# A change to a kernel

A Trainium2 kernel in raw Bass. Each change is traced through the code before it is run; then its result is given, and at the end why.

## The inputs

From the reference program:

~~~python
kernel_name = 'mk_flamingo_gated_d1_seqx_r4_ca9f71'
~~~

The reference program's inputs, by name, type and shape:

~~~text
x: float32 [4, 512, 256]
ctx_512: float32 [4, 1601, 128]
g_xattn: float32 [1]
g_ffn: float32 [1]
L0_xattn_Wk: float32 [256, 256]
L0_xattn_bk: float32 [256]
L0_xattn_Wq: float32 [256, 256]
L0_xattn_bq: float32 [256]
L0_xattn_Wv: float32 [256, 256]
L0_xattn_bv: float32 [256]
L0_xattn_Wck: float32 [128, 256]
L0_xattn_bck: float32 [256]
L0_xattn_Wcq: float32 [256, 256]
L0_xattn_bcq: float32 [256]
L0_xattn_Wcv: float32 [128, 256]
L0_xattn_bcv: float32 [256]
L0_xattn_Wp: float32 [256, 256]
L0_xattn_bp: float32 [256]
L0_ffn_sg: float32 [704, 256]
L0_ffn_su: float32 [704, 256]
L0_ffn_sd: float32 [256, 704]
L0_ffn_rg: float32 [7, 704, 256]
L0_ffn_ru: float32 [7, 704, 256]
L0_ffn_rd: float32 [7, 256, 704]
L0_ffn_wr: float32 [7, 256]
L0_ffn_rb: float32 [7]
~~~

## The kernel

This version passes the check below. Parts that the changes do not touch are left out, as marked.

~~~python
from contextlib import ExitStack
import numpy as np
import concourse.bass as bass
from concourse import mybir
F32 = mybir.dt.float32
BF16 = mybir.dt.bfloat16
U32 = mybir.dt.uint32
ACT = mybir.ActivationFunctionType
ALU = mybir.AluOpType
AX_X = mybir.AxisListType.X
P = 128
B, T, C = 4, 512, 256
TC, CC = 1601, 128
H, D = 16, 16
NB = 4
NS = NB + 2
NU = B * H
TT = T // P
NT = B * TT
# ... lines 20 to 22 left out
NE, I = 7, 704
# ... lines 24 to 27 left out
IT = len(CUTS)
WHOLE, REST = divmod(I, P)
SHARED_CUTS = [(i, min(P, I - i)) for i in range(0, I, P)]
assert len(SHARED_CUTS) == IT == WHOLE + 1 and 2 * REST == P
WE = 4 * I + IT * C
NTOK = B * T
# ... lines 34 to 38 left out
SCALE = float(D) ** -0.5
EPS = 1e-5
LOW = -1e30
KROWS = 6 * D
MROWS = 2
VW = 32
# ... lines 45 to 47 left out
MAX_PIECES = [("cross", qt, j) for qt in range(TT) for j in range(NCH)] + [("tail",), ("pair",), ("self", 2), ("self", 3)]
NMAX = len(MAX_PIECES)
X, Y = True, False
GROUPS = [[(X, 0, 0), (X, 1, 512)], [(X, 2, 0), (Y, 0, 512)], [(X, 3, 0), (X, 4, 512)], [(X, 5, 0), (Y, 1, 512)],
# ... lines 52 to 56 left out
NG = len(GROUPS)
# ... lines 58 to 60 left out
EXPS_BY = [2, 4, 6, NG]
MASKS_BY = [1, 2, 3, TT]
REST_CUTS = [(0, 172), (172, 342), (342, T)]
MASKED = [(0, 1), (1, 3), (2, 5), (3, 5)]
WHERE = {(c, kt): BUF_AT[BUFFER[g]] + c0 for g, grp in enumerate(GROUPS) for c, kt, c0 in grp}
NR = 4
VR = 2
CPAD = CT * P
KSIZE, QSIZE = (T + CPAD) // 2, T
HALF = NMAX // 2
MAXED = NMAX + HALF
LN_SUMS_AT, LN_STD_AT, LN_ROWS_AT = [15, 20, 20, 20], [10, 15, 15, 15], [8, 11, 11, 11]
def schedule():
    out = []
    for g in range(NG):
# ... lines 76 to 85 left out
            out.append(("values", 2))
    return out
PE_ORDER = schedule()
ENTRIES = [item for item in PE_ORDER if item[0] in ("max", "spare", "rows")]
RING = 3
# ... lines 91 to 109 stand in the diff
TURN_AHEAD = 4
PREP_CHUNKS = [(0, 401), (401, 801), (801, 1201), (1201, 1601)]
def width(cross, kt):
    return T if cross else T - kt * P
def program(nc, a):
    ctx = ExitStack()
    with ctx:
        def sb(name, shape, dt=F32):
            return ctx.enter_context(nc.sbuf_tensor(name, shape, dt))
        def sem(name):
            return ctx.enter_context(nc.semaphore(name))
# ... lines 121 to 126 stand in the diff
        x = sb("x", [P, NT, C])
        xnT = sb("xnT", [P, B, 2, T])
        yT = xnT[:, :, :, :].rearrange("p b k t -> p (b k) t")
        shared = sb("shared", [P, NT * C])
        xn = shared[:, :].rearrange("p (t c) -> p t c", t=NT)
        parts = [("values", NU * VT * D), ("big", B * TC), ("kst", (NR - 1) * KSIZE), ("qst", (NR - 1) * QSIZE),
                 ("vst", VR * VT * VW), ("wq", 6 * C), ("wck", C), ("wv", 2 * C), ("wcv", C), ("res", NB * 512)]
# ... lines 134 to 140 left out
        v_all = region("values").rearrange("p (u t d) -> p u t d", u=NU, t=VT)
# ... lines 142 to 163 left out
        work = sb("work", [P, 3 * 1024])
        cut = work[:, :].bitcast(BF16).rearrange("p (b i t) -> p b i t", b=NB, i=3)
        res = region("res").rearrange("p (b t) -> p b t", b=NB)
        last_at = place["wq"][0]
        assert last_at + KSIZE + QSIZE <= place["wv"][0]
        kst = [region("kst")[:, r * KSIZE:(r + 1) * KSIZE] for r in range(NR - 1)]
        qst = [region("qst")[:, r * QSIZE:(r + 1) * QSIZE] for r in range(NR - 1)]
# ... lines 171 to 173 left out
        qst = [q.bitcast(BF16).rearrange("p (i t) -> p i t", i=2) for q in qst]
        vst = region("vst").rearrange("p (r t w) -> p r t w", r=VR, t=VT)
        pr = big[:, 0:BUF_END]
        mx = sb("mx", [P, TT, NCH + 1])
        mneg = sb("mneg", [P, 2, TT])
# ... lines 179 to 186 stand in the diff
        lg, key, s1, s2 = [router[:, NT * E8 * i:NT * E8 * (i + 1)].rearrange("p (t e) -> p t e", t=NT)
                        for i in range(4)]
        logit_rows = wp[:, :, :].rearrange("p k c -> p (k c)")
        took = key
        m1 = sb("m1", [P, NT])
# ... lines 192 to 200 left out
        def rt(*shape):
# ... lines 202 to 204 left out
            assert rt_end[0] <= NE * WE
# ... lines 206 to 212 left out
        before, ones, slot_of, bounds, below, tile_no, tile_begin, token_no, spare_row = [
            rconst[:, c0:c1] for c0, c1 in ROUTE_AT]
# ... lines 215 to 239 left out
        sg = shared[:, 0:2 * T].rearrange("p (b t) -> p b t", b=2)
        hT = [work[:, :].rearrange("p (i t) -> p i t", i=IT),
              shared[:, 2 * T:2 * T + IT * T].rearrange("p (i t) -> p i t", i=IT)]
        xg = wp
        yt = bv
        xgT = work[:, 0:4 * P].rearrange("p (b k t) -> p b k t", b=2, k=2)
        gate_s = work[:, 4 * P:4 * P + I].rearrange("p (c i) -> p c i", c=2)
        hid = work[:, 4 * P + I:4 * P + 2 * I].rearrange("p (c i) -> p c i", c=2)
# ... lines 248 to 254 stand in the diff
                 "up2_mm silu2_done h2_done h_turned hT_ready down2_mm y_ready scattered based routed").split()
        S = {n: sem(n) for n in names}
        scr = [S[f"scr{i}"] for i in range(NS)]
        stack = [S[f"stack{i}"] for i in range(NR)]
        sequence = [S["x_first"], S["seq1"], S["seq2"], S["seq3"]]
# ... lines 260 to 263 left out
        def sequences(b0, b1):
            return (x[:, b0 * TT:b1 * TT, :], a["x"][b0 * T:b1 * T].rearrange("(t p) c -> p t c", p=P))
# ... lines 266 to 295 left out
        def mixed(some, others):
            return [p for _, p in sorted([((i + 0.5) / len(l), p) for l in (some, others) for i, p in enumerate(l)])]
        contexts = [mixed([("split", b, 3, hf, c0, c1) for hf in range(2) for c0, c1 in PREP_CHUNKS],
                          [("value", b, t) for t in range(TT, VT)]) for b in range(B)]
        own = [mixed([("split", b, t, hf, 0, T) for t in range(3) for hf in range(2)],
# ... lines 301 to 312 left out
        for n, p in enumerate(pieces):
# ... lines 314 to 317 left out
        LOAD_AFTER = [*range(5), *range(6, 6 + 2 * (len(later_loads) - 8), 2)]
        LOAD_AFTER += [max(SWITCH, LOAD_AFTER[-1]) + 6 + 2 * i for i in range(3)]
        def cut_slot(s):
            if s % NS < NB:
                return cut[:, s % NS, :, :]
            at = (0 if s >= SWITCH else B - 1) * TC + (s % NS - NB) * (3 * T // 2)
            return ctxT[:, at:at + 3 * T // 2].bitcast(BF16).rearrange("p (i t) -> p i t", i=3)
# ... lines 325 to 336 left out
        REST_OF_FIRST = min(n for n, p in enumerate(pieces) if p[0] == "split" and p[4] >= first_cols
# ... lines 338 to 344 left out
        assert len(BIAS_AT) == NT
        def scratch(b, t, hf, c0, c1):
            dst, at = ((q_parts, 0), (q_parts, T), (k_parts, 0), (k_parts, T))[t]
            u0 = b * H + hf * (H // 2)
            return dst[u0:u0 + H // 2, :, :, at + c0:at + c1].rearrange("u d i c -> (u d) i c")
# ... lines 350 to 352 left out
        def _(sp):
            for dst, src in first_loads:
                sp.dma_start(dst, src).then_inc(S["first_load"], 16)
            for dst, src in early_loads:
                sp.dma_start(dst, src).then_inc(S["early"], 16)
            dst, src = sequences(0, 1)
            sp.dma_start(dst, src).then_inc(S["x_first"], 16)
            for dst, src in weight_loads:
                sp.dma_start(dst, src).then_inc(S["loaded"], 16)
            RUNS = ((0, 48), (48, 80), (80, 96))
            def stack_load(u, r, run, q):
                d0, d1 = RUNS[run]
                n = (d1 - d0) // D
                if q:
                    dst = qst[r][d0:d1, :, :].rearrange("p i t -> p (i t)")
                    src = q_parts[bass.ds(u, 1), :, 0:n, :]
                else:
                    dst = kst[r][d0:d1, 0:T + TC]
                    src = k_parts[bass.ds(u, 1), :, 3 - n:3, :]
                sp.dma_start(dst, src.rearrange("a d i t -> (a i) d t")).then_inc(stack[r], 16)
            def stack_loads(u, r):
                for run in range(3):
                    stack_load(u, r, run, True)
                    stack_load(u, r, run, False)
            def rows_load(v, r):
                sp.wait_ge(S["rows_evac"], v + 1)
                sp.dma_start(qst[r][KROWS:KROWS + MROWS, :, :].rearrange("p i t -> p (i t)"), rowst[:, :]
                             ).then_inc(S["rows_ready"], 16)
            first_stacks = [(r, r, run, q) for r in range(NR - 1) for run in range(3) for q in (True, False)]
            for n, p in enumerate(pieces):
# ... lines 383 to 387 left out
                if i == 0:
                    for k in range(NS):
                        sp.wait_ge(scr[k], 16 * uses(k, FIRST))
                    sp.wait_ge(S["pool_chain"], 3 * NR)
                    sp.wait_ge(S["setup_done"], 1)
                if 0 <= i < len(first_stacks):
                    stack_load(*first_stacks[i])
                sp.wait_ge(S["split_done"], s + 1)
                sp.dma_start(scratch(b, t, hf, c0, c1), cut_slot(s)[:, :, 0:c1 - c0]).then_inc(scr[s % NS], 16)
                if s == ROWS_LOAD_AT:
                    rows_load(0, 0)
                if s == LOAD_AFTER[-3]:
                    for k in range(NB, NS):
                        sp.wait_ge(scr[k], 16 * uses(k, SWITCH))
                if s in LOAD_AFTER:
                    dst, src, landed = later_loads[LOAD_AFTER.index(s)]
                    sp.dma_start(dst, src).then_inc(landed, 16)
            sp.wait_ge(S["pool_chain"], 3 * NR + 1)
            stack_loads(NR - 1, NR - 1)
            for k in range(NS):
                sp.wait_ge(scr[k], 16 * uses(k, NSPLIT))
            rows_load(1, 1)
            def sums_store(v):
                sp.wait_ge(S["o_evac"], v + 1)
                sp.dma_start(o_parts[bass.ds(v, 1)].rearrange("a p t -> (a p) t"), osb).then_inc(S["o_written"], 16)
            def parts_load(j):
# ... lines 414 to 448 stand in the diff
            sp.wait_ge(S["routed"], 1)
            sp.dma_start(weights[:, NE - 1, :], a["experts"][NE - 1]).then_inc(S["routed_load"], 16)
            for b in range(B):
                sp.wait_ge(S["acc_done"], b + 1)
                sp.dma_start(a["out"][b * T:(b + 1) * T].rearrange("(t p) c -> p t c", p=P),
                             x[:, b * TT:(b + 1) * TT, :]).then_inc(S["based"], 16)
            sp.wait_ge(S["based"], 16 * B)
            sp.wait_ge(S["scattered"], 16 * NSLOT)
        @block.tensor
        def _(pe):
            def layer_turn(bank, b, k):
                for t in range(TT):
                    mm = pe.transpose(bank[:, t * P:(t + 1) * P], xn[:, b * TT + t, k * P:(k + 1) * P], ident[:, :])
                return mm
            def max_product(v, r, c, out):
                kind = MAX_PIECES[c][0]
# ... lines 465 to 467 left out
                if kind == "cross":
                    _, qt, j = MAX_PIECES[c]
                    mm = pe.matmul(out, qx[:, qt * P:(qt + 1) * P],
                                   ks[0:KROWS, T + j * CHUNK:T + (j + 1) * CHUNK], start=True, stop=True)
                elif kind == "tail":
                    for qt in range(TT):
                        mm = pe.matmul(out[:, qt * TAIL:(qt + 1) * TAIL], qx[:, qt * P:(qt + 1) * P],
                                       ks[0:KROWS, T + NCH * CHUNK:T + TC], start=True, stop=True)
                elif kind == "pair":
# ... lines 477 to 486 left out
            def bank_free(u, *item):
# ... lines 488 to 490 left out
                step = u if at >= 0 else u - 1
                if before[0] == "max":
                    n = step * NMAX + (before[1] + 1)
                    if not (isinstance(n, int) and n <= 0):
                        pe.wait_ge(S["max_red"], min(n, NU * NMAX - MAXED) if isinstance(n, int) else n)
                elif before[0] == "rows":
                    pe.wait_ge(S["rows_evac"], step + 2)
            def max_piece(u, r, c):
                bank_free(u, "max", c)
                v, piece, slot = (u + 1, c + HALF, r + 1) if c < HALF else (u + 2, c - HALF, r + 2)
                max_product(v, slot % NR, piece, bank_of("max", c)).then_inc(S["max_mm"], 1)
            def max_rows(v, out):
                pe.wait_ge(S["m_split"], v + 1)
                pe.matmul(out[0:MROWS * 2 * TT, 0:P], mparts[:, :, :, :].rearrange("q m i t -> q (m i t)"), identb[:, :],
                          start=True, stop=True).then_inc(S["rows_tr"], 1)
            pe.wait_ge(S["first_load"], FIRST_LOADS)
            for n, p in enumerate(pieces):
# ... lines 508 to 517 left out
                if p[0] == "max":
                    _, v, c = p
                    if v == 0 and c == 0:
                        pe.wait_ge(S["pool_chain"], 3 * NR)
# ... lines 522 to 525 left out
                elif p[0] == "turn":
                    if p[2] == 0:
                        pe.wait_ge(S["loaded"], LOADED)
                        pe.wait_ge(S["ln_done"], TT * (b + 1))
# ... lines 530 to 540 left out
                else:
# ... lines 542 to 546 left out
                    else:
                        k0 = (t - TT) * P
                        kn = min(P, TC - k0)
                        mm = pe.matmul(bk[0:kn, 0:C], ctxT[:, b * TC + k0:b * TC + k0 + kn], wcv[:, :],
                                       start=True, stop=True)
                mm.then_inc(S["prep_mm"], 1)
            def score(u, r, g, i):
# ... lines 554 to 557 left out
                if cross:
                    mm = pe.matmul(bk[:, 0:w], kst[r][0:KROWS + MROWS, T + kt * P:T + (kt + 1) * P],
                                   qst[r][0:KROWS + MROWS, 1, :], start=True, stop=True)
                else:
                    mm = pe.matmul(bk[:, o0:o0 + w], kst[r][0:KROWS + MROWS, kt * P:(kt + 1) * P],
                                   qst[r][0:KROWS + MROWS, 0, kt * P:T], start=True, stop=True)
                if i == len(GROUPS[g]) - 1:
                    mm.then_inc(S["qk_done"], 1)
            def values(u, r, phase):
                pe.wait_ge(S["exp_done"], u * NG + EXPS_BY[phase])
                pe.wait_ge(S["masked"], u * TT + MASKS_BY[phase])
                for n, (cross, kt) in enumerate(PHASES[phase]):
                    rest = cross and kt == CT - 1
                    kn = CTAIL if rest else P
                    first = 0 if cross else kt * P
                    for b0, b1, q in [(*c, q) for q, c in enumerate(REST_CUTS)] if rest else [(first, T, kt % 3 if cross else 3)]:
                        c0 = WHERE[cross, kt] + b0 - first
                        mm = pe.matmul(ps[32 * q:32 * q + VW, 6, b0:b1], vst[0:kn, r % VR, TT + kt if cross else kt, :],
# ... lines 576 to 582 stand in the diff
                        if item[2] == 0:
                            if g == 0:
                                pe.wait_ge(S["rows_ready"], u * 16 + 16)
                            if prev or g >= 2:
                                pe.wait_ge(S["exp_done"], u * NG + (g - 1))
                        score(u, r, g, item[2])
                    elif item[0] == "values" and item[1] == NPH - 1:
                        if prev:
                            values(u - 1, (r - 1) % NR, NPH - 1)
                    elif item[0] == "values":
                        if item[1] == 0:
                            pe.wait_ge(S["v_ready"], u + 1)
                            if prev:
                                pe.wait_ge(S["o_evac"], u)
                        values(u, r, item[1])
                    elif item[0] == "rows" and nxt:
                        bank_free(u, "rows")
                        max_rows(u + 1, bank_of("rows"))
                    elif item[0] == "max":
                        c = item[1]
                        if c < HALF and nxt:
                            max_piece(u, r, c)
                        elif c >= HALF and nxt2:
                            if c == HALF:
                                r2 = (r + 2) % NR
                                pe.wait_ge(stack[r2], (u + 2 - r2) * (96 // NR) + 96)
                            max_piece(u, r, c)
                if isinstance(u, int) and u == 1:
                    pe.wait_ge(S["pool_chain"], 3 * NR + 3)
            pe.wait_ge(S["prep_freed"], len(pieces))
            run_steps(pe, step)
            values(NU - 1, (NU - 1) % NR, NPH - 1)
            def logits():
                pe.wait_ge(S["wr_ready"], 1)
                pe.wait_ge(S["xn_freed"], 2 * B)
                for k in range(2):
                    for b in range(B):
                        mm = pe.matmul(ps7[VW * b:VW * (b + 1), :], wr_cols[:, k, :], xnT[:, b, k, :],
# ... lines 621 to 628 left out
            pe.wait_ge(S["max_red"], NU * NMAX - MAXED)
            pe.wait_ge(S["rows_evac"], NU)
            def project(b):
                pe.wait_ge(S["y_done"], 2 * b + 2)
                for t in range(b * TT, (b + 1) * TT):
                    bk = ps[:, 4 + t % 3, 0:C]
                    if t == 2:
                        pe.wait_ge(S["o_evac"], NU)
# ... lines 637 to 641 left out
            def turn_xn(b):
                pe.wait_ge(S["ln_done"], NT + TT * (b + 1))
# ... lines 644 to 649 left out
            def shared_up(tb, it0=0, it1=IT):
                for it in range(it0, it1):
                    k0 = tb * IT + it
                    if k0 >= 2:
                        pe.wait_ge(S["h_done"], k0 - 1)
                    elif k0 == 0:
                        pe.wait_ge(S["xn_freed"], 2)
                    for j, w0 in enumerate((it * P, I + REST + it * P) if it < WHOLE else (it * P,)):
                        for k in range(2):
                            mm = pe.matmul(ps[:, 2 * (k0 % 2) + j, :], wgus[:, k, w0:w0 + P],
# ... lines 660 to 738 left out
            shared_up(0, SPLIT_UP, IT)
# ... lines 740 to 774 left out
        def _(act):
# ... lines 776 to 792 left out
            def rows(v, out):
                act.wait_ge(S["rows_tr"], v + 1)
                if not (isinstance(v, int) and v == 0):
                    act.wait_ge(S["rows_ready"], v * 16)
                act.activation(rowst[:, :], out[0:MROWS * 2 * TT, 0:P], ACT.Copy).then_inc(S["rows_evac"], 1)
# ... lines 798 to 809 left out
                    act.wait_ge(S["masks_load"], MASKS)
                    act.activation(tg[:, :], gates[:, :], ACT.Tanh).then_inc(S["tanh_done"], 1)
            second_part(splits[-1])
            def sums_out(u):
                act.wait_ge(S["pv_done"], u * NPH)
# ... lines 815 to 821 stand in the diff
                        act.wait_ge(S["pv_done"], u * NPH)
                    if g == 6:
                        act.wait_ge(S["pv_done"], u * NPH + 2)
                    n = sum(width(c, kt) for c, kt, _ in GROUPS[g])
                    c0 = BUF_AT[BUFFER[g]]
                    act.activation(pr[:, c0:c0 + n],
                                   ps[:, 2 * (g % 2):2 * (g % 2) + 2, :].rearrange("p b n -> p (b n)")[:, 0:n],
                                   ACT.Exp, scale=SCALE).then_inc(S["exp_done"], 1)
                    if g == 1 and prev:
                        if isinstance(u, int) and u == 1:
                            for k in range(NB):
                                act.wait_ge(scr[k], 16 * uses(k, NSPLIT))
                        sums_out(u)
                    if g == 5 and nxt:
                        rows(u + 1, bank_of("rows"))
            for k in range(NB, NS):
                act.wait_ge(scr[k], 16 * uses(k, NSPLIT))
            run_steps(act, step)
            act.wait_ge(S["qk_done"], NU * NG)
            act.dma_start(weights[:, SHARED, :], a["experts"][SHARED]).then_inc(S["shared_load"], 16)
            sums_out(NU)
# ... lines 843 to 846 left out
            def shared_silu(tb, it0=0, it1=IT):
                for it, (i0, m) in [*enumerate(SHARED_CUTS)][it0:it1]:
                    k0 = tb * IT + it
                    act.wait_ge(S["up_mm"], k0 + 1)
                    if k0 >= 2:
                        act.wait_ge(S["h_done"], k0 - 1)
                    else:
# ... lines 854 to 859 stand in the diff
            shared_silu(0, 0, SPLIT_UP)
            deviations(4 + B, 3, 4)
            shared_silu(0, SPLIT_UP, IT)
            for b in range(1, B):
# ... lines 864 to 892 left out
        def _(pool):
            pool.memset(v_all[:, :, VT - 1, :], 0.0).then_inc(S["pool_chain"], 1)
            pool.wait_ge(S["pool_chain"], 1)
            pool.memset(vst[:, :, :, D + 1:VW], 0.0).then_inc(S["pool_chain"], 1)
            pool.wait_ge(S["pool_chain"], 2)
            pool.memset(vst[:, :, :, D:D + 1], 1.0).then_inc(S["pool_chain"], 1)
            pool.wait_ge(S["pool_chain"], 3)
            def fill_rows(r, n):
                pool.memset(kst[r][0:KROWS, T + TC:T + CPAD], 0.0).then_inc(S["pool_chain"], 1)
                pool.wait_ge(S["pool_chain"], n + 1)
                pool.memset(kst[r][KROWS:KROWS + MROWS, 0:T + TC], 1.0).then_inc(S["pool_chain"], 1)
                pool.wait_ge(S["pool_chain"], n + 2)
                pool.memset(kst[r][KROWS:KROWS + MROWS, T + TC:T + CPAD], 0.0).then_inc(S["pool_chain"], 1)
                pool.wait_ge(S["pool_chain"], n + 3)
            for r in range(NR - 1):
                fill_rows(r, 3 + 3 * r)
            for n, p in enumerate(pieces):
# ... lines 910 to 919 left out
                if n in BIAS_AT:
                    tile = BIAS_AT.index(n)
                    pool.wait_ge(S["bias_gated"], 1)
                    pool.wait_ge(S["ln_done"], (tile // TT + 1) * TT)
                    pool.wait_ge(S["split_done"], s + 1)
                    pool.tensor_tensor(x[:, tile, :], x[:, tile, :], bv[:, 2, :], ALU.add).then_inc(S["x_biased"], 1)
                    pool.wait_ge(S["x_biased"], tile + 1)
            def value_copy(v, r):
                src = v_all[:, bass.ds(v, 1), :, :]
# ... lines 929 to 937 stand in the diff
                y = group_out(j)
                pool.tensor_tensor(y, y, cross_num[0], ALU.add).then_inc(S["num_half"], 1)
                pool.wait_ge(S["num_half"], j + 1)
                pool.nop(nofuse=True)
                pool.tensor_tensor(y, y, cross_num[1], ALU.add).then_inc(S["num_sum"], 1)
# ... lines 943 to 953 stand in the diff
                pool.tensor_tensor(y, y, self_num, ALU.add).then_inc(S["y_done"], 1)
                pool.wait_ge(S["y_done"], j + 1)
                pool.nop(nofuse=True).then_inc(S["parts_free"], 1)
            def mask(u, n0, n1):
                for n in range(n0, n1):
                    kt, g = MASKED[n]
                    exps = pr[:, WHERE[Y, kt]:WHERE[Y, kt] + P]
                    pool.wait_ge(S["exp_done"], u * NG + (g + 1))
                    pool.nop(nofuse=True)
# ... lines 963 to 982 stand in the diff
            pool.wait_ge(S["v_ready"], 1)
            fill_rows(NR - 1, 3 * NR)
            pool.nop(nofuse=True).then_inc(S["parts_free"], 1)
            run_steps(pool, step)
            den_sums(NGRP - 1)
            num_sums(NGRP - 1)
            outputs(NGRP - 1)
            def gather(i):
                if i >= 2:
                    pool.wait_ge(S["turned"], i - 1)
                pool.indirect_dma_start(out=xg[:, i % 2, :], out_offset=None, in_=xn_rows,
                                        in_offset=bass.IndirectOffsetOnAxis(slot_table[:, i, 0:1], 0)
                                        ).then_inc(gathered[i % 2], 16)
            def scatter(i):
# ... lines 997 to 1001 left out
                pool.indirect_dma_start(out=a["out"], out_offset=bass.IndirectOffsetOnAxis(slot_table[:, i, 1:2], 0),
                                        in_=yt[:, i % 2, :], in_offset=None, compute_op=ALU.add).then_inc(S["scattered"], 16)
            pool.wait_ge(S["first_rows"], 16)
            pool.wait_ge(S["rows_out"], 16 * B)
# ... lines 1006 to 1014 left out
        def _(dve):
            chain = [0]
            def link(ins):
                chain[0] += 1
                ins.then_inc(S["dve_chain"], 1)
                dve.wait_ge(S["dve_chain"], chain[0])
# ... lines 1021 to 1024 left out
            def variances(t0, t1):
# ... lines 1026 to 1028 left out
                dve.tensor_scalar(sd[:, t0:t1], mv[:, t0:t1, 1], EPS, None, ALU.add).then_inc(S["std_ready"], 1)
            def scale_rows(t):
                dve.tensor_scalar(xn[:, t, :], x[:, t, :], mv[:, t, 0:1], rs[:, t:t + 1],
                                  ALU.subtract, ALU.mult).then_inc(S["ln_done"], 1)
            def reduce_bank(v, c, out):
                piece = MAX_PIECES[c]
                if c == 0 and not (isinstance(v, int) and v == 0):
                    dve.wait_ge(S["m_all"], v)
                if piece[0] == "pair" and not (isinstance(v, int) and v == 0):
                    dve.wait_ge(S["m_split"], v)
# ... lines 1039 to 1047 left out
            def reduce_piece(u, c):
                dve.wait_ge(S["max_mm"], u * NMAX + (c + 1))
                v, piece = (u + 1, c + HALF) if c < HALF else (u + 2, c - HALF)
                reduce_bank(v, piece, bank_of("max", c)).then_inc(S["max_red"], 1)
            def max_parts(v, i):
                if i == 0:
                    if not (isinstance(v, int) and v == 0):
                        dve.wait_ge(S["max_red"], v * NMAX + (NMAX - MAXED))
                    dve.tensor_reduce(mneg[:, 1, :], mx[:, :, :], AX_X, ALU.max).then_inc(S["m_all"], 1)
                if i == 1:
                    dve.wait_ge(S["m_all"], v + 1)
                    dve.tensor_scalar(mparts[:, 0, :, :], mneg[:, :, :], -1.0, None, ALU.mult).then_inc(S["m_hi"], 1)
                if i == 2:
                    dve.wait_ge(S["m_hi"], v + 1)
                    dve.scalar_tensor_tensor(out=mparts[:, 1, :, :], in0=mneg[:, :, :], scalar=-1.0,
                                             in1=mparts[:, 0, :, :], op0=ALU.mult, op1=ALU.subtract
                                             ).then_inc(S["m_split"], 1)
            dve.wait_ge(S["early"], EARLY)
            dve.wait_ge(S["pool_chain"], 1)
            for n, p in enumerate(pieces):
                bk = ps[:, n % 7, :]
                b = p[1]
                for later in range(B):
# ... lines 1071 to 1077 left out
                    if ahead == LN_ROWS_AT[later]:
                        dve.wait_ge(S["sqrt_done"], 1 + later)
                        link(dve.reciprocal(rs[:, t0:t0 + TT], sd[:, t0:t0 + TT]))
# ... lines 1081 to 1087 left out
                if n == SETUP + 12:
                    dve.wait_ge(S["tanh_done"], 1)
                    dve.tensor_scalar(bv[:, 2, :], bv[:, 2, :], tg[:, 0:1], None, ALU.mult).then_inc(S["bias_gated"], 1)
# ... lines 1091 to 1102 left out
                elif p[0] == "split":
# ... lines 1104 to 1108 left out
                    dve.scalar_tensor_tensor(out=res_slot(s)[:, 0:c1 - c0], in0=bk[:, 0:c1 - c0],
                                             scalar=bqk[:, t, hf:hf + 1], in1=cut_slot(s)[:, place_of(t)[0], 0:c1 - c0],
                                             op0=ALU.add, op1=ALU.subtract).then_inc(S["prep_freed"], 1)
                else:
                    t = p[2]
                    kn = CTAIL if t == VT - 1 else P
                    dve.tensor_tensor(v_all[0:kn, b * H:(b + 1) * H, t, :],
# ... lines 1116 to 1138 stand in the diff
                    dve.wait_ge(S["rows_out"], 16 * B)
                if tb >= 2:
# ... lines 1141 to 1146 stand in the diff
                                      ALU.mult).then_inc(S["h_done"], 1)
            dve.wait_ge(S["late"], LATE)
            link(dve.memset(wr_cols[:, :, :], 0.0))
            dve.tensor_copy(wr_cols[:, :, 0:NE], wr[:, :, :]).then_inc(S["wr_ready"], 1)
            dve.wait_ge(S["x_biased"], NT)
# ... lines 1152 to 1158 left out
            def tail_scale(t):
                if t % TT == 0:
                    dve.wait_ge(S["sqrt_done"], 1 + B + t // TT)
                    link(dve.reciprocal(rs[:, t:t + TT], sd[:, t:t + TT]))
                scale_rows(t)
            def residual(t):
                dve.wait_ge(S["proj_mm"], t + 1)
                dve.scalar_tensor_tensor(out=x[:, t, :], in0=ps[:, 4 + t % 3, 0:C], scalar=tg[:, 0:1], in1=x[:, t, :],
                                         op0=ALU.mult, op1=ALU.add).then_inc(S["x2_ready"], 1)
            early = NT - TT
            for t in range(early):
                residual(t)
                if t >= 1:
# ... lines 1172 to 1182 stand in the diff
                if t > early:
                    tail_stats(t - 1)
            tail_stats(NT - 1)
            for t in range(early, NT):
                tail_scale(t)
            shared_hidden(0, SPLIT_UP, IT)
# ... lines 1189 to 1192 left out
            for b in range(B):
                ins = dve.tensor_tensor(lg[:, b * TT:(b + 1) * TT, 0:NE],
                                        ps7.rearrange("p (t b w) -> p t b w", t=TT, b=B)[:, :, b, 0:NE],
                                        rb[:, 0:NE].unsqueeze(1).to_broadcast([P, TT, NE]), ALU.add)
            link(ins)
            def first_largest(src, m, s):
                full = [P, NT, E8]
                link(dve.tensor_reduce(m[:, :], src[:, :, :], AX_X, ALU.max))
                link(dve.tensor_tensor(s[:, :, :], src[:, :, :], m[:, :].unsqueeze(2).to_broadcast(full), ALU.is_equal))
                link(dve.tensor_tensor(key[:, :, :], s[:, :, :], desc[:, :].unsqueeze(1).to_broadcast(full), ALU.mult))
                link(dve.tensor_reduce(km[:, :], key[:, :, :], AX_X, ALU.max))
                link(dve.tensor_tensor(s[:, :, :], key[:, :, :], km[:, :].unsqueeze(2).to_broadcast(full), ALU.is_equal))
            first_largest(lg, m1, s1)
            shared_hidden(1, 1, 2)
            link(dve.scalar_tensor_tensor(out=lg[:, :, :], in0=s1[:, :, :], scalar=-3e38, in1=lg[:, :, :],
                                          op0=ALU.mult, op1=ALU.add))
            first_largest(lg, m2, s2)
            dve.tensor_tensor(took, s1, s2, ALU.add).then_inc(S["took_ready"], 1)
            dve.tensor_tensor(e2[:, :], m2[:, :], m1[:, :], ALU.subtract).then_inc(S["gap_ready"], 1)
            def token_weights():
                dve.wait_ge(S["exp2_done"], 1)
                link(dve.tensor_scalar(rd[:, :], e2[:, :], 1.0, None, ALU.add))
                link(dve.reciprocal(rd[:, :], rd[:, :]))
                link(dve.tensor_scalar(weight[:, 0, :], rd[:, :], tg[:, 1:2], None, ALU.mult))
                link(dve.tensor_tensor(weight[:, 1, :], weight[:, 0, :], e2[:, :], ALU.mult))
            def shared_out(tb):
                dve.wait_ge(S["down_mm"], tb + 1)
                for t in range(TT):
                    n = tb * TT + t
                    ins = dve.scalar_tensor_tensor(out=x[:, n, :], in0=ps[:, 4 + t // 2, (t % 2) * C:(t % 2 + 1) * C],
                                                   scalar=tg[:, 1:2], in1=x[:, n, :], op0=ALU.mult, op1=ALU.add)
                ins.then_inc(S["acc_done"], 1)
            def first_slots():
# ... lines 1226 to 1228 left out
                for i, d in enumerate(steps):
                    old, new = running[:, i % 2], running[:, 1 - i % 2]
                    link(dve.tensor_tensor(new[:, LEAD:, :], old[:, LEAD:, :], old[:, LEAD - d:LEAD - d + NT, :], ALU.add))
                sums_to = running[:, len(steps) % 2]
                link(dve.tensor_tensor(counts, sums_to[:, LEAD - 1:LEAD - 1 + NT, :],
                                       ps[:, 6, 0:NT * E8].rearrange("p (t e) -> p t e", t=NT), ALU.add))
                dve.wait_ge(S["route_load"], 16)
                full = [P, E8, NT]
                link(dve.tensor_tensor(passed, sums_to[:, LEAD + NT - 1, :].unsqueeze(2).to_broadcast(full),
                                       bounds.unsqueeze(1).to_broadcast(full), ALU.is_gt))
                link(dve.tensor_reduce(ntiles, passed, AX_X, ALU.add))
                link(dve.tensor_tensor(earlier, ntiles.unsqueeze(1).to_broadcast([P, E8, E8]),
                                       below.rearrange("p (a b) -> p a b", a=E8), ALU.mult))
                link(dve.tensor_reduce(start, earlier, AX_X, ALU.add))
                full = [P, NSLOT, NE - 1]
                link(dve.tensor_tensor(reached, tile_no.unsqueeze(2).to_broadcast(full),
                                       start[:, 1:NE].unsqueeze(1).to_broadcast(full), ALU.is_ge))
                link(dve.tensor_reduce(expert_no, reached, AX_X, ALU.add))
                link(dve.tensor_copy(tile_expert[:, :], expert_no))
                link(dve.tensor_scalar(start, start, float(P), None, ALU.mult))
                link(dve.tensor_tensor(at, counts, start.unsqueeze(1).to_broadcast([P, NT, E8]), ALU.add))
                for k, s in enumerate((s1, s2)):
                    link(dve.tensor_tensor(taken, s, at, ALU.mult))
                    link(dve.tensor_reduce(slot[:, k, :], taken, AX_X, ALU.add))
            def table_parts(k):
                full = [P, NT, NSLOT + 1]
                link(dve.tensor_tensor(from_tile, slot[:, k, :].unsqueeze(2).to_broadcast(full),
                                       tile_begin.unsqueeze(1).to_broadcast(full), ALU.is_ge))
                link(dve.tensor_reduce(slot_tile[:, k, :], from_tile[:, :, 1:NSLOT + 1], AX_X, ALU.add))
# ... lines 1258 to 1288 left out
            def hidden(i):
                for c in range(2):
                    dve.wait_ge(S["silu2_done"], i * 2 + (c + 1))
                    dve.tensor_tensor(hid[:, c, :], gate_s[:, c, :], ps[:, 2 * c + 1, 0:CH], ALU.mult).then_inc(S["h2_done"], 1)
# ... lines 1293 to 1376 left out
~~~

## The check

Each version is built for the chip and then run in the instruction-level simulator with its race detector on. The run must end, and the outputs must be finite and agree with the reference within bounds. A version can fail by a data race, a semaphore race, a deadlock, NaN or inf, wrong values, a read of memory that it has not written, or a refusal by the build. The simulator fills memory that was never written with NaN and refuses most reads of bytes that still belong to an earlier tile.

## Change 1, to the kernel above

~~~diff
--- before.py
+++ after.py
@@ -91,19 +91,20 @@
 assert len(ENTRIES) % RING == 0
 XN_BANK = [0, 1, 4, 5, 6, 4, 5, 6]
 SCALE_LAG = 5
-SPLIT_UP = 3
+SPLIT_UP = 4
 GH = P // D
 NGRP = NU // GH
-TURNS = (NU - 2 - 2) // GH
-CROSS_RECIP_AT, SELF_RECIP_AT = HALF + 4, HALF + 6
-assert GH % NR == 0 and TURNS == NGRP - 1
+BEGUN = GH // 2
+TURNS = NGRP - 1
+SUMS_IN, RECIP_IN, OUT_IN, RECIP_AT = 5, 6, 7, 3
+assert GH % NR == 0 and BEGUN % NR == 0 and BEGUN >= 2
 def run_steps(eng, step):
-    step(0, 0, False, True, True)
-    step(1, 1, True, True, True)
+    for u in range(BEGUN):
+        step(u, u % NR, u > 0, True, True)
     with eng.Fori(0, TURNS) as i:
         for h in range(GH):
-            step(i * GH + (h + 2), (h + 2) % NR, True, True, True, i if h == GH - 1 else None)
-    for u in range(GH * TURNS + 2, NU):
+            step(i * GH + (BEGUN + h), h % NR, True, True, True, i, h)
+    for u in range(GH * TURNS + BEGUN, NU):
         step(u, u % NR, True, u + 1 < NU, u + 2 < NU)
 FIRST_AHEAD = 16
 AHEAD = 10
@@ -121,6 +122,7 @@
         q_parts = nc.dram_tensor("q_parts", (NU, D, 3, 2 * T), BF16, kind="Internal").ap()
         k_parts = nc.dram_tensor("k_parts", (NU, D, 3, T + TC), BF16, kind="Internal").ap()
         o_parts = nc.dram_tensor("o_parts", (NU, P, T), F32, kind="Internal").ap()
+        recip_rows = nc.dram_tensor("recip_rows", (NGRP, 2, GH, T), F32, kind="Internal").ap()
         xn_rows = nc.dram_tensor("xn_rows", (NTOK, C), F32, kind="Internal").ap()
         ps = ctx.enter_context(nc.psum_tensor("ps", [P, 7, 512], F32))
         ps7 = ctx.enter_context(nc.psum_tensor("ps7", [P, 512], F32))
@@ -179,8 +181,10 @@
         mparts = sb("mparts", [P, MROWS, 2, TT], BF16)
         rowst = sb("rowst", [MROWS * 2 * TT, P], BF16)
         osb = work[:, 2 * T:3 * T]
-        cross_den = [work[:, 3 * T:4 * T], work[:, 0:T], work[:, T:2 * T]]
-        self_den, self_num = work[:, 4 * T:5 * T], work[:, 5 * T:6 * T]
+        DW = T // D
+        den = work[:, 0:4 * DW].rearrange("p (q t) -> p q t", q=4)
+        recip = work[:, 4 * DW:6 * DW].rearrange("p (s t) -> p s t", s=2)
+        cross_recip, self_recip, self_num = [work[:, i * T:(i + 1) * T] for i in (3, 4, 5)]
         cross_num = [shared[:, 6 * T:7 * T], shared[:, 7 * T:8 * T]]
         wr_cols = sb("wr_cols", [P, 2, VW])
         router = sb("router", [P, 4 * NT * E8])
@@ -248,7 +252,7 @@
         hidT = work[:, 4 * P + 2 * I:4 * P + 2 * I + IT * P].rearrange("p (i t) -> p i t", i=IT)
         names = ("loaded first_load early late masks_load x_first seq1 seq2 seq3 setup_done ln_done std_ready sqrt_done prep_mm prep_freed hi_done mid_done "
                  "split_done scr0 scr1 scr2 scr3 scr4 scr5 stack0 stack1 stack2 stack3 v_ready qk_done exp_done pv_done max_mm max_red "
-                 "m_all m_hi m_split rows_tr rows_evac rows_ready masked o_evac o_written parts_free parts_in den_half den_sum num_half num_sum cross_recip self_recip y_cross y_self y_done dve_chain "
+                 "m_all m_hi m_split rows_tr rows_evac rows_ready masked o_evac o_written parts_free parts_in den_half den_sum num_half num_sum recip_done recip_out recip_in y_cross y_self y_done dve_chain "
                  "pool_chain proj_mm xn_turned xn_freed x2_ready tanh_done bias_gated x_biased wr_ready logits_mm logits_out logits_turned gap_ready exp2_done "
                  "first_rows rows_out took_ready counts_mm counts_out lane_ready table_mm table_out "
                  "shared_load routed_load route_load up_mm silu_done h_done down_mm acc_done gathered0 gathered1 turned xT_ready "
@@ -414,35 +418,53 @@
                 sp.wait_ge(S["parts_free"], j + 1)
                 sp.wait_ge(S["o_written"], j * (16 * GH) + 16 * GH)
                 heads = o_parts[bass.ds(j * GH, GH)]
-                for q, dst in enumerate([*cross_den, self_den]):
-                    src = heads[:, VW * q + D:VW * q + D + 1, :].to_broadcast([GH, D, T])
-                    sp.dma_start(dst, src).then_inc(S["parts_in"], 16)
+                for q in range(4):
+                    src = heads[:, VW * q + D:VW * q + D + 1, :].rearrange("u a (d t) -> (u a) d t", t=DW)
+                    sp.dma_start(den[:, q, :], src).then_inc(S["parts_in"], 16)
                 for q, dst in enumerate([yT[:, bass.ds(j, 1), :].rearrange("p a t -> p (a t)"), *cross_num, self_num]):
                     sp.dma_start(dst, heads[:, VW * q:VW * q + D, :]).then_inc(S["parts_in"], 16)
+            def recip_store(j):
+                sp.wait_ge(S["recip_done"], j + 1)
+                for s in range(2):
+                    sp.dma_start(recip_rows[bass.ds(j, 1), s, :, :].rearrange("a u (d t) -> (a u) d t", t=DW), recip[:, s, :]
+                                 ).then_inc(S["recip_out"], 16)
+            def recip_load(j):
+                sp.wait_ge(S["recip_out"], j * 32 + 32)
+                for s, dst in enumerate((cross_recip, self_recip)):
+                    src = recip_rows[bass.ds(j, 1), s, :, :].rearrange("a u t -> (a u) t").unsqueeze(1)
+                    sp.dma_start(dst, src.to_broadcast([GH, D, T])).then_inc(S["recip_in"], 16)
+            for u in range(BEGUN):
+                sp.wait_ge(S["qk_done"], NG * (u + 1))
+                stack_loads(u + NR, u % NR)
+                sums_store(u)
+                rows_load(u + 2, (u + 2) % NR)
             with sp.Fori(0, TURNS) as i:
                 for h in range(GH):
-                    r = h % NR
-                    sp.wait_ge(S["qk_done"], i * (GH * NG) + NG * (h + 1))
-                    stack_loads(i * GH + (NR + h), r)
-                    sums_store(i * GH + h)
-                    rows_load(i * GH + (h + 2), (r + 2) % NR)
-                    if h == GH - 1:
+                    sp.wait_ge(S["qk_done"], i * (GH * NG) + NG * (BEGUN + h + 1))
+                    stack_loads(i * GH + (BEGUN + NR + h), h % NR)
+                    sums_store(i * GH + (BEGUN + h))
+                    if h + 1 == OUT_IN:
+                        recip_load(i)
+                    rows_load(i * GH + (BEGUN + h + 2), (h + 2) % NR)
+                    if BEGUN + h == GH - 1:
                         parts_load(i)
-            for u in range(TURNS * GH, NU):
-                if u + NR < NU:
-                    sp.wait_ge(S["qk_done"], NG * (u + 1))
-                    stack_loads(u + NR, u % NR)
+                    if h + 1 == RECIP_IN:
+                        recip_store(i)
+            for u in range(TURNS * GH + BEGUN, NU):
                 sums_store(u)
                 if u + 2 < NU:
                     rows_load(u + 2, (u + 2) % NR)
             parts_load(NGRP - 1)
+            recip_store(NGRP - 1)
+            recip_load(NGRP - 1)
             sp.wait_ge(S["pv_done"], NU * NPH)
             sp.dma_start(rconst, a["route"]).then_inc(S["route_load"], 16)
             for b in range(B):
                 sp.dma_start(weights[:, b, :], a["experts"][b]).then_inc(S["routed_load"], 16)
-                sp.wait_ge(S["ln_done"], NT + TT * (b + 1))
-                sp.dma_start(xn_rows[b * T:(b + 1) * T].rearrange("(t p) c -> p t c", p=P),
-                             xn[:, b * TT:(b + 1) * TT, :]).then_inc(S["rows_out" if b else "first_rows"], 16)
+                if b:
+                    sp.wait_ge(S["ln_done"], NT + TT * (b + 1))
+                    sp.dma_start(xn_rows[b * T:(b + 1) * T].rearrange("(t p) c -> p t c", p=P),
+                                 xn[:, b * TT:(b + 1) * TT, :]).then_inc(S["rows_out"], 16)
             sp.dma_start(a["out"][NTOK:NTOK + P], xn[:, NT - 1, :]).then_inc(S["rows_out"], 16)
             for e in range(B, NE - 1):
                 sp.dma_start(weights[:, e, :], a["experts"][e]).then_inc(S["routed_load"], 16)
@@ -576,7 +598,7 @@
                                        pr[0:kn, c0:c0 + b1 - b0], start=(phase == 0),
                                        stop=(phase == NPH - 1), skip_group_check=True)
                 mm.then_inc(S["pv_done"], 1)
-            def step(u, r, prev, nxt, nxt2, group=None):
+            def step(u, r, prev, nxt, nxt2, group=None, h=None):
                 for item in PE_ORDER:
                     if item[0] == "score":
                         g = item[1]
@@ -815,7 +837,7 @@
                 if not (isinstance(u, int) and u == 1):
                     act.wait_ge(S["o_written"], u * 16 - 16)
                 act.activation(osb[:, :], ps[:, 6, :], ACT.Copy).then_inc(S["o_evac"], 1)
-            def step(u, r, prev, nxt, nxt2, group=None):
+            def step(u, r, prev, nxt, nxt2, group=None, h=None):
                 for g in range(NG):
                     act.wait_ge(S["qk_done"], u * NG + (g + 1))
                     if g == 2 and prev:
@@ -854,6 +876,8 @@
                         act.wait_ge(S["first_rows"], 16)
                     act.activation(sg[0:m, k0 % 2, :], ps[0:m, 2 * (k0 % 2), :], ACT.Silu).then_inc(S["silu_done"], 1)
             deviations(1 + B, 0, 1)
+            act.wait_ge(S["ln_done"], NT + TT)
+            act.dma_start(xn_rows[0:T].rearrange("(t p) c -> p t c", p=P), xn[:, 0:TT, :]).then_inc(S["first_rows"], 16)
             deviations(2 + B, 1, 2)
             xn_out(0)
             deviations(3 + B, 2, 3)
@@ -929,9 +953,9 @@
                 pool.tensor_copy(vst[:, r % VR:r % VR + 1, :, 0:D], src).then_inc(S["v_ready"], 1)
             def den_sums(j):
                 pool.wait_ge(S["parts_in"], j * 128 + 128)
-                pool.tensor_tensor(cross_den[0], cross_den[0], cross_den[1], ALU.add).then_inc(S["den_half"], 1)
+                pool.tensor_tensor(den[:, 0, :], den[:, 0, :], den[:, 1, :], ALU.add).then_inc(S["den_half"], 1)
                 pool.wait_ge(S["den_half"], j + 1)
-                pool.tensor_tensor(cross_den[0], cross_den[0], cross_den[2], ALU.add).then_inc(S["den_sum"], 1)
+                pool.tensor_tensor(den[:, 2, :], den[:, 0, :], den[:, 2, :], ALU.add).then_inc(S["den_sum"], 1)
             def group_out(j):
                 return yT[:, bass.ds(j, 1), :].rearrange("p a t -> p (a t)")
             def num_sums(j):
@@ -943,11 +967,10 @@
                 pool.wait_ge(S["num_sum"], j + 1)
             def outputs(j):
                 y = group_out(j)
-                pool.wait_ge(S["cross_recip"], j + 1)
+                pool.wait_ge(S["recip_in"], j * 32 + 32)
                 pool.nop(nofuse=True)
-                pool.tensor_tensor(y, y, cross_den[0], ALU.mult).then_inc(S["y_cross"], 1)
-                pool.wait_ge(S["self_recip"], j + 1)
-                pool.tensor_tensor(self_num, self_num, self_den, ALU.mult).then_inc(S["y_self"], 1)
+                pool.tensor_tensor(y, y, cross_recip, ALU.mult).then_inc(S["y_cross"], 1)
+                pool.tensor_tensor(self_num, self_num, self_recip, ALU.mult).then_inc(S["y_self"], 1)
                 pool.wait_ge(S["y_cross"], j + 1)
                 pool.wait_ge(S["y_self"], j + 1)
                 pool.nop(nofuse=True)
@@ -963,20 +986,19 @@
                     pool.affine_select(out=exps, in_=exps, pattern=[[1, P]], compare_op=ALU.is_ge, fill=0.0, base=0,
                                        channel_multiplier=-1).then_inc(S["masked"], 1)
                     pool.wait_ge(S["masked"], u * TT + (n + 1))
-            def step(u, r, prev, nxt, nxt2, group=None):
+            def step(u, r, prev, nxt, nxt2, group=None, h=None):
                 mask(u, 0, 1)
                 if nxt:
                     if prev:
                         pool.wait_ge(S["pv_done"], u * NPH)
                     value_copy(u + 1, (r + 1) % NR)
                     pool.wait_ge(S["v_ready"], u + 2)
-                if group is not None:
+                mask(u, 1, 2)
+                mask(u, 2, TT)
+                if h == SUMS_IN:
                     den_sums(group)
-                mask(u, 1, 2)
-                if group is not None:
                     num_sums(group)
-                mask(u, 2, TT)
-                if group is not None:
+                if h == OUT_IN:
                     outputs(group)
             pool.wait_ge(S["prep_freed"], len(pieces))
             value_copy(0, 0)
@@ -1116,23 +1138,18 @@
                                       bk[0:kn, 0:C].rearrange("p (h d) -> p h d", h=H),
                                       bv[0:kn, 0 if t < TT else 1, :].rearrange("p (h d) -> p h d", h=H),
                                       ALU.add).then_inc(S["prep_freed"], 1)
-            def cross_reciprocals(j):
+            def reciprocals(j):
                 dve.wait_ge(S["den_sum"], j + 1)
-                dve.reciprocal(cross_den[0], cross_den[0]).then_inc(S["cross_recip"], 1)
-            def self_reciprocals(j):
-                dve.wait_ge(S["parts_in"], j * 128 + 128)
-                dve.reciprocal(self_den, self_den).then_inc(S["self_recip"], 1)
-            def step(u, r, prev, nxt, nxt2, group=None):
+                dve.reciprocal(recip[:, :, :], den[:, 2:4, :]).then_inc(S["recip_done"], 1)
+            def step(u, r, prev, nxt, nxt2, group=None, h=None):
                 for c in range(NMAX):
                     if (c < HALF and nxt) or (c >= HALF and nxt2):
                         reduce_piece(u, c)
                     if nxt and c == HALF - 1:
                         for i in range(3):
                             max_parts(u + 1, i)
-                    if group is not None and c == CROSS_RECIP_AT:
-                        cross_reciprocals(group)
-                    if group is not None and c == SELF_RECIP_AT:
-                        self_reciprocals(group)
+                    if h == RECIP_IN and c == RECIP_AT:
+                        reciprocals(group)
             run_steps(dve, step)
             def shared_hidden(tb, it0=0, it1=IT):
                 if tb == 1 and it0 == 0:
@@ -1141,6 +1158,10 @@
                     dve.wait_ge(S["down_mm"], tb - 1)
                 for it, (i0, m) in [*enumerate(SHARED_CUTS)][it0:it1]:
                     k0 = tb * IT + it
+                    if k0 == 0:
+                        dve.wait_ge(S["recip_out"], 32 * NGRP)
+                    if k0 == 3:
+                        dve.wait_ge(S["y_cross"], NGRP)
                     dve.wait_ge(S["silu_done"], k0 + 1)
                     up = ps[0:m, 2 * (k0 % 2) + 1, :] if it < WHOLE else ps[m:2 * m, 2 * (k0 % 2), :]
                     dve.tensor_tensor(hT[tb % 2][0:m, it, :], sg[0:m, k0 % 2, :], up,
@@ -1172,11 +1193,11 @@
                     tail_stats(t - 1)
                 if t >= SCALE_LAG:
                     tail_scale(t - SCALE_LAG)
+                if t == 9:
+                    reciprocals(NGRP - 1)
             tail_stats(early - 1)
             for t in range(early - SCALE_LAG, early):
                 tail_scale(t)
-            self_reciprocals(NGRP - 1)
-            cross_reciprocals(NGRP - 1)
             shared_hidden(0, 0, SPLIT_UP)
             for t in range(early, NT):
                 residual(t)
~~~

### Trace

1. Hunks in order.
 - Constants: SPLIT_UP 3→4, BEGUN = 4, TURNS = 7. `run_steps` is now 0..3, then 8i+4+h, then 60..63.
 - New DRAM tensor `recip_rows`.
 - `work` is re-carved: `den` cols 0..127, `recip` 128..191, `osb` 1024..1535, `cross_recip` 1536.., `self_recip` 2048.., `self_num` 2560...
 - Semaphores: cross_recip and self_recip leave; recip_done, recip_out and recip_in arrive.
 - SP: new loop, compact `den` loads, `recip_store`, `recip_load`. The first `xn_rows` store leaves SP.
 - PE and ACT `step` take `h`. ACT issues the first `xn_rows` store.
 - Pool: `den_sums`, `outputs` and the placement of group work.
 - DVE: one `reciprocals`, waits at k0 == 0 and k0 == 3, and the last call moved to t == 9.

2. Unit numbering. NU = 64, GH = 8, NGRP = 8. The loop covers 4..59 and the tail 60..63. The slot argument `h % NR` equals (8i+4+h) % 4. Steps 0..3 have slots 0..3, with `prev` false only for 0. The special cases `u == 1` in PE and ACT still meet a Python int. For u = 2, ACT waits `o_written` for 16, which store 0 supplies. The numbering is consistent.

3. SP stack loads. The prologue loads units 4..7 after qk_done NG*(u+1). The loop loads 8i+8+h after qk_done of unit 8i+4+h, into the same slot, last unit 63. The tail loads none, and needs none since 60+4 = 64. Are the removed tail waits on `qk_done` missed? `rows_load(62, 2)` overwrites rows last read by unit 58, and SP already waited for unit 59. `rows_load(63, 3)` overwrites unit 59's rows, covered by that same wait. Each is used once.

4. Load of group sums. At h = 3 the unit is 8i+7; `sums_store(8i+7)` has been issued, and `parts_load(i)` waits `o_written` for 128i+128. Group 0: stores 0..7, 128 increments. Group 6: 56 stores, 896. Group 7 follows store 63, 1024. `parts_in` gets 4+4 DMAs, 128 per group, which matches `j * 128 + 128`.

5. Shapes. A source row is [8,1,512], split to [8,16,32]; the destination is [128,32]. Partition 16u+d holds times 32d..32d+31. The merge "(u a)" has a of size one, so it names 8 addresses of stride P*T; how the builder treats it is not printed, and mathematically it is regular. `recip_store` writes [128,32] to "(a u) d t" of a contiguous [1,8,512], so row u gets time 32d+t back. `recip_load` gives row u to partitions 16u..16u+15, the same partitions as the numerator rows of head u. The SBUF side steps partitions only in dim 0.

6. Are the right sums inverted? Pool writes den0 = den0+den1, waits `den_half`, then den2 = den0+den2. DVE inverts `den[:, 2:4, :]`, that is cross total and self. Slot 0 goes to `cross_recip`, slot 1 to `self_recip`. The self part is DMA data; DVE sees it through `den_sum`, whose producer followed the `parts_in` wait. Every partition and column is written before it is read.

7. One turn, i = 0, for a hang.
 - SP at h = 3 issues parts after `rows_load(9)`, which needs ACT's rows in step 8.
 - Pool runs `den_sums(0)` and `num_sums(0)` at h = 5, step 9, after all masks and the value copy.
 - DVE inverts at h = 6, step 10, c = 3.
 - SP at h = 5 first does `rows_load(11)`, which needs rows in step 10, then waits `recip_done` 1.
 - Could that starve step 10? Stack loads for unit 14 are held back, yet PE asks for unit 14 only in step 12.
 - SP at h = 6 waits for `o_evac` 11, made in step 11 after g = 1, then `recip_out` 32, and loads.
 - Pool waits `recip_in` 32 at the end of step 11, having already finished its masks and the copy for 12.
 Nothing SP awaits lies behind that Pool wait. The last turn has the same distances.

8. Reuse between groups. The new `den`, numerator and y loads of j+1 wait `parts_free` j+2, which follows `y_done` of j, which follows `recip_in` of j, issued after `recip_done` and `recip_out`. That protects `den` from DVE's read, `recip` from the store's read, and `cross_recip`/`self_recip` from Pool's reads, since SP issues `recip_load(j+1)` after `parts_load(j+1)`. Each j also has its own `recip_rows` area. The DRAM read after write is gated by `recip_out` at 32j+32, the full count of both DMAs, as the Trainium skill's page on DMA requires for a dependent DMA.

9. Semaphore ambiguity: could `recip_out` 32j+32 be filled by a later store? Store j+1 is issued only after SP passes the load of j. `recip_in` is likewise not advanced for j+1 until outputs(j) finishes.

10. Tail on SP and DVE. SP: `parts_load(7)` needs `parts_free` 8, from outputs(6) in step 59. Then it waits `recip_done` 8. DVE gives it at t == 9. To get there, `residual(9)` needs project(2), which waits `y_done` 6, already reached in the turns. `tail_scale(4)` needs `sqrt_done` 6 from ACT. No ring through group 7: only project(3) waits `y_done` 8, and residual 12 is later.

11. ACT's new wait `ln_done` NT+TT = 20 comes before `deviations(2+B,1,2)`. Does DVE need ACT before reaching 20? `tail_scale(0)` to `tail_scale(3)` run at t = 5..8 and need only `sqrt_done` 5, given by the preceding `deviations(1+B,0,1)`. ACT's next square root is needed at t = 9. PE's `turn_xn(0)` has the same `ln_done` threshold and thus must already lie after project(2)'s first tile. It does not lock.

12. The moved store. `first_rows` still totals 16, `rows_out` 3+1 stores = 64 = 16*B. `shared_silu` waits `first_rows` before overwriting `shared[:, 0:2T]`, exactly xn tiles 0..3, so the DMA's read is protected. Pool waits `first_rows` as before.

13. hT[0] over `work` in the tail. k0 = 0 writes cols 0..511, where `recip` is read by the store: wait `recip_out` 256. k0 = 1 holds nothing live. k0 = 2 is `osb`: SP issued the final reciprocal store after `o_written` 1024, so the recip_out wait covers it. k0 = 3 is `cross_recip`: wait `y_cross` 8. k0 = 4 and 5 touch `self_recip` and `self_num`; with SPLIT_UP = 4 they come in the second call, after `residual(12)`, behind project(3) and `y_done` 8.

14. SPLIT_UP = 4 in the other engines. ACT's k0 = 3 waits `h_done` 2, PE's likewise, banks 2 and 3; project(3) uses 4..6. `h_done` 4 needs `y_cross` 8, which depends on `recip_in`, already released by t == 9. PE's first call of `shared_up` is left out; the second starts at SPLIT_UP.

15. Operands: Pool touches SBUF only; DVE's reciprocal is [128,2,32] in F32; ACT's DMA is a plain copy. One semaphore more is the net growth.

16. Weighing: no fault found. The riskiest access is hT[0]'s fourth slice over `cross_recip`, closed by `dve.wait_ge(S["y_cross"], NGRP)`; next is `recip` under slice 0, closed by the `recip_out` wait. Remaining doubt rests on the size-one merge and on unprinted PE order. The forecast is a pass.

Verdict before the run: it passes the check (chance of passing: 84 in 100).

### Result

The version passed the check. It also gave the right result on a Trainium2 chip.

## Why change 1 passed

A near version failed with a data race:

~~~text
RaceCondition: Single-core race (core 0)
WRITE(work) without proper synchronization with prior op READ(work) that updates recip_out to 240, but this WRITE only waited on recip_out >= 224. The prior op is SDMA packets on HWDGE queue of SP (qSPDynamicHW) engines 0,1,2,3,4,5,6,7,8,9,10,11,12,13,14,15 (#687 on engine 0).
Prior Instruction I-674 :  SP DMACopy wait:S[recip_done]>=8 out=[dt.float32@recip_rows_set+57344:[[32, 128], [1, 32]]] in=[dt.float32@work_set+128:[[3072, 128], [1, 32]]] queue=qSPDynamicHW mode=Copy oob_is_err=True cce_op=AluOpType.bypass single_packet=False ant_dge_precooked=True  update:S[recip_out]+=16
[cut]
~~~

From that version to this one:

~~~diff
--- before.py
+++ after.py
@@ -1159,4 +1159,8 @@
                 for it, (i0, m) in [*enumerate(SHARED_CUTS)][it0:it1]:
                     k0 = tb * IT + it
+                    if k0 == 0:
+                        dve.wait_ge(S["recip_out"], 32 * NGRP)
+                    if k0 == 3:
+                        dve.wait_ge(S["y_cross"], NGRP)
                     dve.wait_ge(S["silu_done"], k0 + 1)
                     up = ps[0:m, 2 * (k0 % 2) + 1, :] if it < WHOLE else ps[m:2 * m, 2 * (k0 % 2), :]
~~~

The fragile place is the reuse of `work` by `hT[0]` after the last group. Slice 0 covers columns 0 to 511, and `recip` lies in columns 128 to 191. Slice 3 starts at column 1536, where `cross_recip` lies.

DVE produces the last reciprocals itself, but SP's store reads them afterwards by DMA, and nothing in DVE's own queue covers that read. The near version lacked both waits. Its message names the store at `work_set+128`, the first of group 7's two, which raises `recip_out` to 240. DVE was known to be past only 224 = 7 × 32, knowledge that comes through `den_sum` from SP's wait in `recip_load(6)`. The writer is not named; likely it is the product for k0 == 0.

`dve.wait_ge(S["recip_out"], 32 * NGRP)` asks for 256, so both stores have read `recip`. The rule comes from the message, and the Trainium skill's DMA page says that only the full count means completion.

`dve.wait_ge(S["y_cross"], NGRP)` guards slice 3. What happens without that line alone was not run. In the kernel before, no DMA read the reciprocals, slice 0 was `cross_den[1]`, ordered by `den_sum`, and `SPLIT_UP = 3` left slice 3 until after `residual(t)` for the last tiles.

The trace in hindsight. The forecast was right. Step 13 decided it: it maps each slice of `hT[0]` to its last reader and gives the `recip_out` wait of 256 for slice 0 and `y_cross` 8 for slice 3. 

Steps 11 and 14 rest partly on PE order that is left out. Step 5 left the size-one merge "(u a)" open; the build and the right result on the chip settle it. The pass also settles the unprinted PE order against a deadlock in the simulator, and the chip run completed.

To carry over. When a result that an engine produces is newly sent out by DMA from scratch space that the same engine later reuses, check for a wait on the last store's full completion count before the reuse. When a split constant moves a slice earlier, check that slice's last reader as well.
